# A change to a kernel

A Trainium2 kernel in Tile for eight cores. Each change is traced through the code before it is run; then its result is given, and at the end why.

## The inputs

From the reference program:

~~~python
kernel_name = 'mk_prb_d2_jaxref_r8_97765e'
~~~

The reference program's inputs, by name, type and shape, before any split over the cores:

~~~text
L0_attn_x: bfloat16 [4, 1024, 128]
L0_attn_wq: bfloat16 [128, 128]
L0_attn_aq: bfloat16 [16, 128]
L0_attn_bq: bfloat16 [128, 16]
L0_attn_wk: bfloat16 [128, 128]
L0_attn_ak: bfloat16 [16, 128]
L0_attn_bk: bfloat16 [128, 16]
L0_attn_wv: bfloat16 [128, 128]
L0_attn_av: bfloat16 [16, 128]
L0_attn_bv: bfloat16 [128, 16]
L0_attn_wo: bfloat16 [128, 128]
L0_attn_ao: bfloat16 [16, 128]
L0_attn_bo: bfloat16 [128, 16]
L0_ffn_Wr: bfloat16 [128, 8]
L0_ffn_W1: bfloat16 [8, 128, 512]
L0_ffn_W2: bfloat16 [8, 512, 128]
L0_ffn_W3: bfloat16 [8, 128, 512]
L1_attn_W: bfloat16 [768, 128]
L1_attn_b: bfloat16 [768]
L1_attn_Wd: bfloat16 [128, 256]
L1_ffn_gate_w: bfloat16 [128, 8]
L1_ffn_gate_b: bfloat16 [8]
L1_ffn_w1: bfloat16 [8, 128, 512]
L1_ffn_b1: bfloat16 [8, 512]
L1_ffn_w2: bfloat16 [8, 512, 128]
L1_ffn_b2: bfloat16 [8, 128]
~~~

## The kernel

This version passes the check below.

~~~python
import concourse.bass as bass
from concourse import mybir
from concourse.masks import make_identity
AF = mybir.ActivationFunctionType
ALU = mybir.AluOpType
BF = mybir.dt.bfloat16
F32 = mybir.dt.float32
U32 = mybir.dt.uint32
AX = mybir.AxisListType
ET = mybir.EngineType
GROUPS = [
    [(0, 0, 512)],
    [(1, 0, 448), (7, 448, 64)],
    [(2, 0, 384), (6, 384, 128)],
    [(3, 0, 320), (5, 320, 192)],
    [(4, 0, 256)],
]
def input_shard_spec():
    return {"L0_attn_x": (("core_a", "core_b"), None, None)}
def kernel(tc, ins, outs):
    nc = tc.nc
    V, S, G, T = nc.vector, nc.scalar, nc.gpsimd, nc.tensor
    with tc.sbuf_pool(name="cst", bufs=1) as cst, tc.sbuf_pool(name="wk", bufs=2) as wk:
        _body(tc, nc, V, S, G, T, cst, wk, ins, outs)
def _body(tc, nc, V, S, G, T, cst, wk, ins, outs):
    ins = {k: v[tuple(slice(None) for _ in v.shape)] for k, v in ins.items()}
    pid_sp = nc.sync.partition_id()
    x_all = cst.tile([128, 8, 128], BF, name="x_all")
    nc.sync.dma_start(out=x_all[:], in_=ins["L0_attn_x"].rearrange("b (p c) d -> p (b c) d", p=128))
    x_own = cst.tile([128, 4, 128], BF, name="x_own")
    xo_src = ins["L0_attn_x"].rearrange("b (m h r c) d -> (b h) m r (c d)", h=2, r=16, c=4)
    nc.sync.dma_start(out=x_own[:].rearrange("p c d -> p (c d)"), in_=xo_src[bass.ds(pid_sp % 2, 1)])
    w4 = cst.tile([128, 4, 128], BF, name="w4")
    a4 = cst.tile([16, 4, 128], BF, name="a4")
    b4 = cst.tile([128, 4, 16], BF, name="b4")
    for i, n in enumerate("qkvo"):
        nc.gpsimd.dma_start(out=w4[:, i, :], in_=ins["L0_attn_w" + n])
        nc.gpsimd.dma_start(out=a4[:, i, :], in_=ins["L0_attn_a" + n])
        nc.gpsimd.dma_start(out=b4[:, i, :], in_=ins["L0_attn_b" + n])
    wr_b = cst.tile([128, 2, 8], BF, name="wr_b")
    nc.sync.dma_start(out=wr_b[:, 0, :], in_=ins["L0_ffn_Wr"])
    nc.sync.dma_start(out=wr_b[:, 1, :], in_=ins["L1_ffn_gate_w"])
    W1 = cst.tile([128, 8, 512], BF, name="W1")
    W3 = cst.tile([128, 8, 512], BF, name="W3")
    W2 = cst.tile([128, 8, 4, 128], BF, name="W2")
    U1 = cst.tile([128, 8, 512], BF, name="U1")
    U2 = cst.tile([128, 8, 4, 128], BF, name="U2")
    for e in range(0, 8, 2):
        nc.sync.dma_start(out=W1[:, e:e + 2], in_=ins["L0_ffn_W1"][e:e + 2].rearrange("e d f -> d e f"))
        nc.sync.dma_start(out=W3[:, e:e + 2], in_=ins["L0_ffn_W3"][e:e + 2].rearrange("e d f -> d e f"))
        nc.sync.dma_start(out=W2[:, e:e + 2], in_=ins["L0_ffn_W2"][e:e + 2].rearrange("e (p b) d -> p e b d", b=4))
    wg = cst.tile([128, 6, 128], BF, name="wg")
    nc.sync.dma_start(out=wg[:], in_=ins["L1_attn_W"].rearrange("(k p) d -> p k d", p=128))
    wd = cst.tile([128, 256], BF, name="wd")
    nc.sync.dma_start(out=wd[:], in_=ins["L1_attn_Wd"])
    bg_b = cst.tile([128, 6], BF, name="bg_b")
    nc.sync.dma_start(out=bg_b[:], in_=ins["L1_attn_b"].rearrange("(k p) -> p k", p=128))
    gb_b = cst.tile([1, 8], BF, name="gb_b")
    nc.sync.dma_start(out=gb_b[:], in_=ins["L1_ffn_gate_b"].unsqueeze(0))
    b1_b = cst.tile([128, 8, 4], BF, name="b1_b")
    nc.sync.dma_start(out=b1_b[:], in_=ins["L1_ffn_b1"].rearrange("e (p b) -> p e b", b=4))
    b2_b = cst.tile([8, 128], BF, name="b2_b")
    nc.sync.dma_start(out=b2_b[:], in_=ins["L1_ffn_b2"])
    for e in range(0, 8, 4):
        nc.sync.dma_start(out=U1[:, e:e + 4], in_=ins["L1_ffn_w1"][e:e + 4].rearrange("e d f -> d e f"))
        nc.sync.dma_start(out=U2[:, e:e + 4], in_=ins["L1_ffn_w2"][e:e + 4].rearrange("e (p b) d -> p e b d", b=4))
    id_f = cst.tile([128, 128], F32, name="id_f")
    make_identity(nc, id_f[:])
    id_b = cst.tile([128, 128], BF, name="id_b")
    G.tensor_copy(id_b[:], id_f[:])
    msk2 = cst.tile([128, 2, 64], BF, name="msk2")
    G.memset(msk2[:], 1.0)
    G.affine_select(out=msk2[:], in_=msk2[:], pattern=[[64, 2], [1, 64]], compare_op=ALU.is_ge, fill=0.0, base=0, channel_multiplier=-1)
    kmask = cst.tile([128, 4], F32, name="kmask")
    V.reduce_sum(out=kmask[:], in_=id_f[:].rearrange("p (i j d) -> p j i d", j=4, d=8), axis=AX.XY)
    iota8 = cst.tile([128, 8], F32, name="iota8")
    G.iota(iota8[:], pattern=[[1, 8]], base=0, channel_multiplier=0, allow_small_or_imprecise_dtypes=True)
    vaug = cst.tile([128, 8, 4, 4, 32], BF, name="vaug")
    G.memset(vaug[:], 0.0)
    ones_j = cst.tile([128, 4, 32], BF, name="ones_j")
    G.memset(ones_j[:], 0.0)
    for j in range(4):
        G.memset(ones_j[:, j, 8 * j:8 * j + 8], 1.0)
    ones1 = cst.tile([1, 128], F32, name="ones1")
    G.memset(ones1[:], 1.0)
    pid_v = V.partition_id()
    h_v = pid_v % 2
    msk = cst.tile([128, 1, 64], BF, name="msk")
    V.tensor_copy(msk[:], msk2[:, bass.ds(h_v, 1), :])
    def ln_stats(x, n, name):
        st = wk.tile([128, 8, 6], F32, name="st", tag="st")
        mv = cst.tile([128, n, 2], F32, name=name + "mv")
        for c in range(n):
            V.bn_stats(out=st[:, c, :], in_=x[:, c, :])
        for c in range(n):
            V.bn_aggr(out=mv[:, c, :], in_=st[:, c, :])
        rs = cst.tile([128, n], F32, name=name + "rs")
        V.tensor_scalar(out=rs[:], in0=mv[:, :, 1], scalar1=1e-5, scalar2=None, op0=ALU.add)
        S.activation(rs[:], rs[:], AF.Ln)
        S.activation(rs[:], rs[:], AF.Exp, scale=-0.5)
        return mv, rs
    def ln_apply(out, x, mv, rs, n, engs):
        for c in range(n):
            engs[c % len(engs)].tensor_scalar(out=out[:, c, :], in0=x[:, c, :], scalar1=mv[:, c, 0:1], scalar2=rs[:, c:c + 1], op0=ALU.subtract, op1=ALU.mult)
    def own_xnT(psp, xn, name):
        pt = psp.tile([128, 4, 128], F32, name="pt", tag="m")
        for c in range(4):
            T.transpose(pt[:, c, :], xn[:, c, :], id_f[:])
        o32 = cst.tile([128, 512], F32, name=name + "32")
        o16 = cst.tile([128, 512], BF, name=name + "16")
        V.tensor_copy(o16[:].rearrange("d (p c) -> d c p", c=4), pt[:])
        S.copy(o32[:].rearrange("d (p c) -> d c p", c=4), pt[:])
        return o32, o16
    def router(psp, x32, wr, name, bias=None, eps=False):
        lg = psp.tile([128, 4, 8], F32, name="lg", tag="m")
        for c in range(4):
            T.matmul(lg[:, c, :], lhsT=x32[:, c::4], rhs=wr, start=True, stop=bias is None)
            if bias is not None:
                T.matmul(lg[:, c, :], lhsT=ones1[:], rhs=bias, start=False, stop=True)
        l = cst.tile([128, 4, 8], F32, name=name + "l")
        V.tensor_copy(l[:], lg[:])
        mx = cst.tile([128, 4, 8], F32, name=name + "mx")
        ix = cst.tile([128, 4, 8], U32, name=name + "ix")
        for c in range(4):
            V.max(out=mx[:, c, :], in_=l[:, c, :])
        for c in range(4):
            V.max_index(out=ix[:, c, :], in_max=mx[:, c, :], in_values=l[:, c, :])
        ixf = cst.tile([128, 4, 2], F32, name=name + "ixf")
        V.tensor_copy(ixf[:], ix[:, :, 0:2])
        ex = cst.tile([128, 4, 8], F32, name=name + "ex")
        V.tensor_tensor(out=ex[:], in0=mx[:], in1=mx[:, :, 0:1].broadcast_to([128, 4, 8]), op=ALU.subtract)
        S.activation(ex[:], ex[:], AF.Exp)
        den = cst.tile([128, 4, 1], F32, name=name + "den")
        V.tensor_tensor(out=den[:], in0=ex[:, :, 0:1], in1=ex[:, :, 1:2], op=ALU.add)
        if eps:
            sm = cst.tile([128, 4, 1], F32, name=name + "sm")
            V.reduce_sum(out=sm[:], in_=ex[:], axis=AX.X)
            V.scalar_tensor_tensor(out=den[:], in0=sm[:], scalar=1e-9, in1=den[:], op0=ALU.mult, op1=ALU.add)
        V.reciprocal(den[:], den[:])
        w = cst.tile([128, 4, 2], F32, name=name + "w")
        V.tensor_tensor(out=w[:], in0=ex[:, :, 0:2], in1=den[:].broadcast_to([128, 4, 2]), op=ALU.mult)
        cb = cst.tile([128, 4, 8], F32, name=name + "cb")
        cb2 = cst.tile([128, 4, 8], F32, name=name + "cb2")
        io = iota8[:].unsqueeze(1).broadcast_to([128, 4, 8])
        for k, t in ((0, cb), (1, cb2)):
            V.tensor_tensor(out=t[:], in0=io, in1=ixf[:, :, k:k + 1].broadcast_to([128, 4, 8]), op=ALU.is_equal)
            V.tensor_tensor(out=t[:], in0=t[:], in1=w[:, :, k:k + 1].broadcast_to([128, 4, 8]), op=ALU.mult)
        V.tensor_tensor(out=cb[:], in0=cb[:], in1=cb2[:], op=ALU.add)
        return cb
    acc = cst.tile([128, 4, 128], F32, name="acc")
    with tc.manual_schedule(engines={ET.Activation}):
        S.preload_act_table_set("natural_log_exp_and_others")
        with tc.psum_pool(name="psA", bufs=1) as psA:
            mv, rs = ln_stats(x_own, 4, "o")
            xn = cst.tile([128, 4, 128], F32, name="xn")
            ln_apply(xn, x_own, mv, rs, 4, [V])
            xo32, xo16 = own_xnT(psA, xn, "xo")
            wr = cst.tile([128, 2, 8], F32, name="wr")
            V.tensor_copy(wr[:], wr_b[:])
            cb = router(psA, xo32, wr[:, 0, :], "r0")
            mva, rsa = ln_stats(x_all, 8, "a")
            xna = cst.tile([128, 8, 128], BF, name="xna")
            ln_apply(xna, x_all, mva, rsa, 8, [V, G])
            pta = psA.tile([128, 8, 128], BF, name="pta", tag="m")
            for c in range(8):
                T.transpose(pta[:, c, :], xna[:, c, :], id_b[:])
            xaT = cst.tile([128, 1024], BF, name="xaT")
            V.tensor_copy(xaT[:].rearrange("d (p c) -> d c p", c=8), pta[:])
            bt = psA.tile([16, 4, 128], BF, name="bt", tag="m")
            for i in range(4):
                T.transpose(bt[:, i, :], b4[:, i, :], id_b[:])
            bT = cst.tile([16, 4, 128], BF, name="bT")
            V.tensor_scalar(out=bT[:], in0=bt[:], scalar1=1.0 / 16, scalar2=None, op0=ALU.mult)
            wt = psA.tile([128, 4, 128], F32, name="wt", tag="m")
            for i in range(4):
                T.matmul(wt[:, i, :], lhsT=w4[:, i, :], rhs=id_b[:], start=True, stop=False)
                T.matmul(wt[:, i, :], lhsT=a4[:, i, :], rhs=bT[:, i, :], start=False, stop=True)
            WT = cst.tile([128, 4, 128], BF, name="WT")
            V.tensor_copy(WT[:], wt[:])
            pq = psA.tile([128, 512], F32, name="pq", tag="hg", bufs=5)
            T.matmul(pq[:], lhsT=WT[:, 0, :], rhs=xo16[:], start=True, stop=True)
            QT = cst.tile([128, 512], BF, name="QT")
            V.tensor_copy(QT[:], pq[:])
            KT = cst.tile([128, 1024], BF, name="KT")
            for n in range(2):
                pk = psA.tile([128, 512], F32, name="pk", tag="hg", bufs=5)
                T.matmul(pk[:], lhsT=WT[:, 1, :], rhs=xaT[:, 512 * n:512 * n + 512], start=True, stop=True)
                V.tensor_copy(KT[:, 512 * n:512 * n + 512], pk[:])
            KTm = cst.tile([128, 4, 1024], BF, name="KTm")
            for j in range(4):
                V.tensor_scalar(out=KTm[:, j, :], in0=KT[:], scalar1=kmask[:, j:j + 1], scalar2=None, op0=ALU.mult)
            for n in range(2):
                pv = psA.tile([128, 4, 128], F32, name="pv", tag="hg", bufs=5)
                for k in range(4):
                    kb = 4 * n + k
                    T.matmul(pv[:, k, :], lhsT=xaT[:, 128 * kb:128 * kb + 128], rhs=WT[:, 2, :], start=True, stop=True)
                pvr = pv[:].rearrange("p k (i j d) -> p k i j d", j=4, d=8)
                for j in range(4):
                    V.tensor_copy(vaug[:, 4 * n:4 * n + 4, j, :, 8 * j:8 * j + 8], pvr[:, :, :, j, :])
            for e in range(8):
                y = psA.tile([128, 4, 128], F32, name="y", tag="y", bufs=2)
                for f in range(4):
                    ph = psA.tile([128, 512], F32, name="ph", tag="hg", bufs=5)
                    T.matmul(ph[:], lhsT=W1[:, e, f::4], rhs=xo16[:], start=True, stop=True)
                    pg = psA.tile([128, 512], F32, name="pg", tag="hg", bufs=5)
                    T.matmul(pg[:], lhsT=W3[:, e, f::4], rhs=xo16[:], start=True, stop=True)
                    sl = wk.tile([128, 512], BF, name="sl", tag="sl", bufs=4)
                    S.activation(sl[:], ph[:], AF.Silu)
                    ac = wk.tile([128, 512], BF, name="ac", tag="ac", bufs=4)
                    V.tensor_tensor(out=ac[:], in0=sl[:], in1=pg[:], op=ALU.mult)
                    for c in range(4):
                        T.matmul(y[:, c, :], lhsT=ac[:, c::4], rhs=W2[:, e, f, :], start=f == 0 and c == 0, stop=f == 3 and c == 3, skip_group_check=True)
                for c in range(4):
                    V.scalar_tensor_tensor(out=acc[:, c, :], in0=y[:, c, :], scalar=cb[:, c, e:e + 1], in1=x_own[:, c, :] if e == 0 else acc[:, c, :], op0=ALU.mult, op1=ALU.add)
        with tc.psum_pool(name="psB", bufs=1) as psB:
            ctx = psB.tile([128, 512], F32, name="ctx", tag="ctx")
            den = psB.tile([128, 512], F32, name="den", tag="den")
            for j in range(4):
                for gi, grp in enumerate(GROUPS):
                    wid = grp[-1][1] + grp[-1][2]
                    P = wk.tile([128, 4, 512], BF, name="P", tag="P", bufs=3)
                    for i2 in range(2):
                        sc = psB.tile([128, 2, 512], F32, name="sc", tag="sc", bufs=2)
                        for ii in range(2):
                            i = 2 * i2 + ii
                            for kb, off, n in grp:
                                T.matmul(sc[:, ii, off:off + n], lhsT=KTm[32 * i:32 * i + 32, j, 128 * kb:128 * kb + 128], rhs=QT[32 * i:32 * i + 32, 512 - n:512], start=True, stop=True)
                        S.activation(P[:, 2 * i2:2 * i2 + 2, 0:wid], sc[:, :, 0:wid], AF.Exp, bias=-25.0, scale=1.0 / 8.0 ** 0.5)
                    for kb, off, n in grp:
                        G.tensor_tensor(out=P[:, :, off:off + 64], in0=P[:, :, off:off + 64], in1=msk[:].broadcast_to([128, 4, 64]), op=ALU.mult)
                    first, last = (j == 0 and gi == 0), (j == 3 and gi == 4)
                    for kb, off, n in grp:
                        for i in range(4):
                            T.matmul(ctx[32 * i:32 * i + 32, 512 - n:512], lhsT=vaug[:, kb, j, i, :], rhs=P[:, i, off:off + n], start=first, stop=last, skip_group_check=True)
                        for i in range(4):
                            T.matmul(den[32 * i:32 * i + 32, 512 - n:512], lhsT=ones_j[:, j, :], rhs=P[:, i, off:off + n], start=first, stop=last, skip_group_check=True)
            S.preload_act_table_set("natural_log_exp_and_others")
            rden = cst.tile([128, 512], F32, name="rden")
            V.reciprocal(rden[:], den[:])
            cn = cst.tile([128, 512], BF, name="cn")
            V.tensor_tensor(out=cn[:], in0=rden[:], in1=ctx[:], op=ALU.mult)
            po = psB.tile([128, 4, 128], F32, name="po", tag="m")
            for c in range(4):
                T.matmul(po[:, c, :], lhsT=cn[:, c::4], rhs=WT[:, 3, :], start=True, stop=True)
            x1 = cst.tile([128, 4, 128], F32, name="x1")
            V.tensor_tensor(out=x1[:], in0=acc[:], in1=po[:], op=ALU.add)
        with tc.psum_pool(name="psC", bufs=1) as psC:
            wgp = psC.tile([128, 6, 128], BF, name="wgp", tag="m")
            for k in range(6):
                T.transpose(wgp[:, k, :], wg[:, k, :], id_b[:])
            WgT = cst.tile([128, 6, 128], BF, name="WgT")
            V.tensor_copy(WgT[:], wgp[:])
            wdp = psC.tile([128, 2, 128], BF, name="wdp", tag="m")
            for k in range(2):
                T.transpose(wdp[:, k, :], wd[:, 128 * k:128 * k + 128], id_b[:])
            WdT = cst.tile([128, 2, 128], BF, name="WdT")
            V.tensor_scalar(out=WdT[:], in0=wdp[:], scalar1=0.5, scalar2=None, op0=ALU.mult)
            bgh = cst.tile([128, 6], F32, name="bgh")
            V.tensor_scalar(out=bgh[:], in0=bg_b[:], scalar1=0.5, scalar2=None, op0=ALU.mult)
            bgp = cst.tile([128, 6], F32, name="bgp")
            V.tensor_scalar(out=bgp[:], in0=bg_b[:], scalar1=0.5, scalar2=None, op0=ALU.add)
            gbf = cst.tile([1, 8], F32, name="gbf")
            V.tensor_copy(gbf[:], gb_b[:])
            b1f = cst.tile([128, 8, 4], F32, name="b1f")
            V.tensor_copy(b1f[:], b1_b[:])
            b2f = cst.tile([8, 128], F32, name="b2f")
            V.tensor_copy(b2f[:], b2_b[:])
            mv1, rs1 = ln_stats(x1, 4, "n1")
            xn1 = cst.tile([128, 4, 128], F32, name="xn1")
            ln_apply(xn1, x1, mv1, rs1, 4, [V])
            xp32, xp16 = own_xnT(psC, xn1, "xp")
            cb1 = router(psC, xp32, wr[:, 1, :], "r1", bias=gbf[:], eps=True)
            Ft = cst.tile([128, 2, 512], F32, name="Ft")
            Ut = cst.tile([128, 2, 512], F32, name="Ut")
            for g in range(2):
                zs = []
                for k in range(3):
                    z = psC.tile([128, 512], F32, name="z", tag="hg", bufs=4)
                    T.matmul(z[:], lhsT=WgT[:, 2 * k + g, :], rhs=xp16[:], start=True, stop=True)
                    t = wk.tile([128, 512], F32, name="t", tag="t%d" % k)
                    S.activation(t[:], z[:], AF.Tanh, bias=bgh[:, 2 * k + g:2 * k + g + 1], scale=0.5)
                    zs.append((z, t))
                V.tensor_scalar(out=Ft[:, g, :], in0=zs[0][1][:], scalar1=0.5, scalar2=0.5, op0=ALU.mult, op1=ALU.add)
                sg = wk.tile([128, 512], F32, name="sg", tag="sg")
                V.tensor_scalar(out=sg[:], in0=zs[2][1][:], scalar1=0.5, scalar2=0.5, op0=ALU.mult, op1=ALU.add)
                V.scalar_tensor_tensor(out=sg[:], in0=zs[2][0][:], scalar=bgp[:, 4 + g:5 + g], in1=sg[:], op0=ALU.add, op1=ALU.max)
                V.scalar_tensor_tensor(out=Ut[:, g, :], in0=zs[1][1][:], scalar=1.0, in1=sg[:], op0=ALU.add, op1=ALU.mult)
            Fs = cst.tile([128, 2, 8], F32, name="Fs")
            V.tensor_copy(Fs[:], Ft[:, :, 0::64])
            ex = cst.tile([128, 2, 2, 8], F32, name="ex")
            Fr = Ft[:].rearrange("p g (m r) -> p g m r", r=64)
            for g in range(2):
                V.tensor_reduce(out=ex[:, 1, g, :], in_=Fr[:, g], axis=AX.X, op=ALU.mult)
            V.memset(Ft[:, :, 0::64], 0.0)
            hl = cst.tile([128, 2, 512], F32, name="hl")
            for g in range(2):
                V.tensor_tensor_scan(out=hl[:, g, :], data0=Ft[:, g, :], data1=Ut[:, g, :], initial=0.0, op0=ALU.mult, op1=ALU.add)
            V.tensor_copy(ex[:, 0], hl[:, :, 63::64])
            exg = cst.tile([128, 8, 32], F32, name="exg")
            with tc.collective(replica_groups=[list(range(8))], shared_outs=[exg[:]], sems=1) as cc:
                (recv,) = cc.sems
                cc.remote_dma_broadcast_einops(exg[:], ex[:].rearrange("p a g m -> p (a g m)"), remote_sem=recv, repeat="R p f -> S p R f")
                cc.wait_inc(recv, 16, acquire=[exg[:]])
            seq = cst.tile([128, 2, 2, 8, 2], F32, name="seq")
            pr = exg[:].rearrange("p (b h) f -> p b h f", h=2)[:, bass.ds(pid_v // 2, 1)]
            V.tensor_copy(seq[:].rearrange("p a g m h -> p h (a g m)"), pr.rearrange("p b h f -> p (b h) f"))
            C = cst.tile([128, 2, 17], F32, name="C")
            V.memset(C[:], 1.0)
            for g in range(2):
                V.tensor_tensor_scan(out=C[:, g, 1:17], data0=seq[:, 1, g].rearrange("p m h -> p (m h)"), data1=seq[:, 0, g].rearrange("p m h -> p (m h)"), initial=1.0, op0=ALU.mult, op1=ALU.add)
            car = cst.tile([128, 2, 8], F32, name="car")
            V.tensor_tensor(out=car[:].unsqueeze(3), in0=C[:, :, 0:16].rearrange("p g (m h) -> p g m h", h=2)[:, :, :, bass.ds(h_v, 1)], in1=Fs[:].unsqueeze(3), op=ALU.mult)
            V.tensor_tensor(out=Ut[:, :, 0::64], in0=Ut[:, :, 0::64], in1=car[:], op=ALU.add)
            hb = cst.tile([128, 2, 512], BF, name="hb")
            for g in range(2):
                V.tensor_tensor_scan(out=hb[:, g, :], data0=Ft[:, g, :], data1=Ut[:, g, :], initial=0.0, op0=ALU.mult, op1=ALU.add)
            for e in range(8):
                y = psC.tile([128, 4, 128], F32, name="y", tag="y", bufs=2)
                for f in range(4):
                    ph = psC.tile([128, 512], F32, name="ph", tag="hg", bufs=4)
                    T.matmul(ph[:], lhsT=U1[:, e, f::4], rhs=xp16[:], start=True, stop=True)
                    ac = wk.tile([128, 512], BF, name="ac", tag="ac", bufs=4)
                    S.activation(ac[:], ph[:], AF.Gelu, bias=b1f[:, e, f:f + 1])
                    for c in range(4):
                        T.matmul(y[:, c, :], lhsT=ac[:, c::4], rhs=U2[:, e, f, :], start=f == 0 and c == 0, stop=f == 3 and c == 3, skip_group_check=True)
                for c in range(4):
                    V.scalar_tensor_tensor(out=x1[:, c, :], in0=y[:, c, :], scalar=cb1[:, c, e:e + 1], in1=x1[:, c, :], op0=ALU.mult, op1=ALU.add)
            cbp = psC.tile([8, 4, 128], F32, name="cbp", tag="m")
            for c in range(4):
                T.transpose(cbp[:, c, :], cb1[:, c, :], id_f[:])
            cbT = cst.tile([8, 4, 128], F32, name="cbT")
            V.tensor_copy(cbT[:], cbp[:])
            pz = psC.tile([128, 4, 128], F32, name="pz", tag="z")
            for c in range(4):
                T.matmul(pz[:, c, :], lhsT=cbT[:, c, :], rhs=b2f[:], start=True, stop=False)
                for g in range(2):
                    T.matmul(pz[:, c, :], lhsT=hb[:, g, c::4], rhs=WdT[:, g, :], start=False, stop=g == 1)
            ob = cst.tile([128, 512], BF, name="ob")
            V.tensor_tensor(out=ob[:], in0=x1[:].rearrange("p c d -> p (c d)"), in1=pz[:].rearrange("p c d -> p (c d)"), op=ALU.add)
            og = cst.tile([128, 8, 512], BF, name="og")
            with tc.collective(replica_groups=[list(range(8))], shared_outs=[og[:]], sems=1) as cc:
                (recv,) = cc.sems
                cc.remote_dma_broadcast_einops(og[:], ob[:], remote_sem=recv, repeat="R p f -> S p R f")
                cc.wait_inc(recv, 16, acquire=[og[:]])
            ov = outs[0].rearrange("b (m h r c) d -> b h m r (c d)", h=2, r=16, c=4)
            for b in range(4):
                for h in range(2):
                    [nc.sync, nc.scalar][h].dma_start(out=ov[b, h], in_=og[:, 2 * b + h, :])
~~~

## The check

Each version is built for the chip and then run in the instruction-level simulator with its race detector on. The run must end, and the outputs must be finite and agree with the reference within bounds. A version can fail by a data race, a semaphore race, a deadlock, NaN or inf, wrong values, a read of memory that it has not written, or a refusal by the build. The simulator fills memory that was never written with NaN and refuses most reads of bytes that still belong to an earlier tile. Tile gives a tile its slot at its first write; tiles of one tag take their slots in the order in which the code first writes them, while other ready work may be reordered; a deadlock over slots is found when the kernel is built. The race detector takes semaphore waits and drains, with what follows from them, as order. Queue order serves between TensorE's matmuls and transposes, except in the row-tile case below; on another engine it does not order a compute instruction's write after an earlier compute instruction's read, whatever the distance. It also counts as data races, when nothing orders them, two engines on one PSUM bank and 32-partition quadrant, reads included; two matmuls from different row tiles of one tiling mode into one bank and quadrant; and two Pool instructions in which different Q7 cores both read or both write the same 16 partitions, the cores being counted from each operand's start partition. A wait on an engine's compute instruction covers its earlier compute instructions. Most reads of SBUF or PSUM bytes last written under another tensor's name are refused, padding included.

## Change 1, to the kernel above

~~~diff
--- before.py
+++ after.py
@@ -26,18 +26,18 @@
     ins = {k: v[tuple(slice(None) for _ in v.shape)] for k, v in ins.items()}
     pid_sp = nc.sync.partition_id()
     x_all = cst.tile([128, 8, 128], BF, name="x_all")
-    nc.sync.dma_start(out=x_all[:], in_=ins["L0_attn_x"].rearrange("b (p c) d -> p (b c) d", p=128))
     x_own = cst.tile([128, 4, 128], BF, name="x_own")
-    xo_src = ins["L0_attn_x"].rearrange("b (m h r c) d -> (b h) m r (c d)", h=2, r=16, c=4)
-    nc.sync.dma_start(out=x_own[:].rearrange("p c d -> p (c d)"), in_=xo_src[bass.ds(pid_sp % 2, 1)])
     w4 = cst.tile([128, 4, 128], BF, name="w4")
     a4 = cst.tile([16, 4, 128], BF, name="a4")
     b4 = cst.tile([128, 4, 16], BF, name="b4")
-    for i, n in enumerate("qkvo"):
-        nc.gpsimd.dma_start(out=w4[:, i, :], in_=ins["L0_attn_w" + n])
+    wr_b = cst.tile([128, 2, 8], BF, name="wr_b")
+    nc.scalar.dma_start(out=x_all[:], in_=ins["L0_attn_x"].rearrange("b (p c) d -> p (b c) d", p=128))
+    xo_src = ins["L0_attn_x"].rearrange("b (m h r c) d -> (b h) m r (c d)", h=2, r=16, c=4)
+    nc.sync.dma_start(out=x_own[:].rearrange("p c d -> p (c d)"), in_=xo_src[bass.ds(pid_sp % 2, 1)])
+    for i, n in enumerate("kqvo"):
+        nc.gpsimd.dma_start(out=b4[:, i, :], in_=ins["L0_attn_b" + n])
+        nc.sync.dma_start(out=w4[:, i, :], in_=ins["L0_attn_w" + n])
         nc.gpsimd.dma_start(out=a4[:, i, :], in_=ins["L0_attn_a" + n])
-        nc.gpsimd.dma_start(out=b4[:, i, :], in_=ins["L0_attn_b" + n])
-    wr_b = cst.tile([128, 2, 8], BF, name="wr_b")
     nc.sync.dma_start(out=wr_b[:, 0, :], in_=ins["L0_ffn_Wr"])
     nc.sync.dma_start(out=wr_b[:, 1, :], in_=ins["L1_ffn_gate_w"])
     W1 = cst.tile([128, 8, 512], BF, name="W1")
@@ -53,14 +53,14 @@
     nc.sync.dma_start(out=wg[:], in_=ins["L1_attn_W"].rearrange("(k p) d -> p k d", p=128))
     wd = cst.tile([128, 256], BF, name="wd")
     nc.sync.dma_start(out=wd[:], in_=ins["L1_attn_Wd"])
+    gb_b = cst.tile([1, 8], BF, name="gb_b")
+    nc.sync.dma_start(out=gb_b[:], in_=ins["L1_ffn_gate_b"].unsqueeze(0))
+    b2_b = cst.tile([8, 128], BF, name="b2_b")
+    nc.sync.dma_start(out=b2_b[:], in_=ins["L1_ffn_b2"])
     bg_b = cst.tile([128, 6], BF, name="bg_b")
     nc.sync.dma_start(out=bg_b[:], in_=ins["L1_attn_b"].rearrange("(k p) -> p k", p=128))
-    gb_b = cst.tile([1, 8], BF, name="gb_b")
-    nc.sync.dma_start(out=gb_b[:], in_=ins["L1_ffn_gate_b"].unsqueeze(0))
     b1_b = cst.tile([128, 8, 4], BF, name="b1_b")
     nc.sync.dma_start(out=b1_b[:], in_=ins["L1_ffn_b1"].rearrange("e (p b) -> p e b", b=4))
-    b2_b = cst.tile([8, 128], BF, name="b2_b")
-    nc.sync.dma_start(out=b2_b[:], in_=ins["L1_ffn_b2"])
     for e in range(0, 8, 4):
         nc.sync.dma_start(out=U1[:, e:e + 4], in_=ins["L1_ffn_w1"][e:e + 4].rearrange("e d f -> d e f"))
         nc.sync.dma_start(out=U2[:, e:e + 4], in_=ins["L1_ffn_w2"][e:e + 4].rearrange("e (p b) d -> p e b d", b=4))
@@ -68,6 +68,10 @@
     make_identity(nc, id_f[:])
     id_b = cst.tile([128, 128], BF, name="id_b")
     G.tensor_copy(id_b[:], id_f[:])
+    perm = cst.tile([128, 2, 128], BF, name="perm")
+    G.memset(perm[:], 0.0)
+    for k in range(2):
+        G.tensor_copy(perm[:, k, :].rearrange("p (i jj r) -> p i jj r", jj=2, r=16)[:, :, :, 0:8], id_b[:].rearrange("p (i k jj d) -> p k i jj d", k=2, jj=2, d=8)[:, k])
     msk2 = cst.tile([128, 2, 64], BF, name="msk2")
     G.memset(msk2[:], 1.0)
     G.affine_select(out=msk2[:], in_=msk2[:], pattern=[[64, 2], [1, 64]], compare_op=ALU.is_ge, fill=0.0, base=0, channel_multiplier=-1)
@@ -77,10 +81,9 @@
     G.iota(iota8[:], pattern=[[1, 8]], base=0, channel_multiplier=0, allow_small_or_imprecise_dtypes=True)
     vaug = cst.tile([128, 8, 4, 4, 32], BF, name="vaug")
     G.memset(vaug[:], 0.0)
-    ones_j = cst.tile([128, 4, 32], BF, name="ones_j")
-    G.memset(ones_j[:], 0.0)
     for j in range(4):
-        G.memset(ones_j[:, j, 8 * j:8 * j + 8], 1.0)
+        o = 16 * (j % 2) + 8
+        G.memset(vaug[:, :, j, :, o:o + 8], 1.0)
     ones1 = cst.tile([1, 128], F32, name="ones1")
     G.memset(ones1[:], 1.0)
     pid_v = V.partition_id()
@@ -111,8 +114,9 @@
         V.tensor_copy(o16[:].rearrange("d (p c) -> d c p", c=4), pt[:])
         S.copy(o32[:].rearrange("d (p c) -> d c p", c=4), pt[:])
         return o32, o16
-    def router(psp, x32, wr, name, bias=None, eps=False):
-        lg = psp.tile([128, 4, 8], F32, name="lg", tag="m")
+    def router(psp, x32, wr, name, bias=None, eps=False, use_tanh=False, lg=None):
+        if lg is None:
+            lg = psp.tile([128, 4, 8], F32, name="lg", tag="m")
         for c in range(4):
             T.matmul(lg[:, c, :], lhsT=x32[:, c::4], rhs=wr, start=True, stop=bias is None)
             if bias is not None:
@@ -129,7 +133,14 @@
         V.tensor_copy(ixf[:], ix[:, :, 0:2])
         ex = cst.tile([128, 4, 8], F32, name=name + "ex")
         V.tensor_tensor(out=ex[:], in0=mx[:], in1=mx[:, :, 0:1].broadcast_to([128, 4, 8]), op=ALU.subtract)
-        S.activation(ex[:], ex[:], AF.Exp)
+        if use_tanh:
+            S.activation(ex[:], ex[:], AF.Tanh, scale=0.5)
+            om = cst.tile([128, 4, 8], F32, name=name + "om")
+            V.tensor_scalar(out=om[:], in0=ex[:], scalar1=-1.0, scalar2=1.0, op0=ALU.mult, op1=ALU.add)
+            V.reciprocal(om[:], om[:])
+            V.scalar_tensor_tensor(out=ex[:], in0=ex[:], scalar=1.0, in1=om[:], op0=ALU.add, op1=ALU.mult)
+        else:
+            S.activation(ex[:], ex[:], AF.Exp)
         den = cst.tile([128, 4, 1], F32, name=name + "den")
         V.tensor_tensor(out=den[:], in0=ex[:, :, 0:1], in1=ex[:, :, 1:2], op=ALU.add)
         if eps:
@@ -147,103 +158,194 @@
             V.tensor_tensor(out=t[:], in0=t[:], in1=w[:, :, k:k + 1].broadcast_to([128, 4, 8]), op=ALU.mult)
         V.tensor_tensor(out=cb[:], in0=cb[:], in1=cb2[:], op=ALU.add)
         return cb
-    acc = cst.tile([128, 4, 128], F32, name="acc")
-    with tc.manual_schedule(engines={ET.Activation}):
+    cbd = nc.dram_tensor("cbd", [8, 512], F32)
+    with tc.manual_schedule(engines={ET.Activation, ET.PE}):
         S.preload_act_table_set("natural_log_exp_and_others")
-        with tc.psum_pool(name="psA", bufs=1) as psA:
+        with tc.psum_pool(name="psB", bufs=1) as psB:
+            def bank(name, shape=(128, 512), dt=F32):
+                return psB.tile(list(shape), dt, name=name, tag="hg", bufs=3)
+            mva, rsa = ln_stats(x_all, 8, "a")
+            xna = cst.tile([128, 8, 128], BF, name="xna")
+            ln_apply(xna, x_all, mva, rsa, 8, [V, V, G])
             mv, rs = ln_stats(x_own, 4, "o")
             xn = cst.tile([128, 4, 128], F32, name="xn")
-            ln_apply(xn, x_own, mv, rs, 4, [V])
-            xo32, xo16 = own_xnT(psA, xn, "xo")
-            wr = cst.tile([128, 2, 8], F32, name="wr")
-            V.tensor_copy(wr[:], wr_b[:])
-            cb = router(psA, xo32, wr[:, 0, :], "r0")
-            mva, rsa = ln_stats(x_all, 8, "a")
-            xna = cst.tile([128, 8, 128], BF, name="xna")
-            ln_apply(xna, x_all, mva, rsa, 8, [V, G])
-            pta = psA.tile([128, 8, 128], BF, name="pta", tag="m")
-            for c in range(8):
-                T.transpose(pta[:, c, :], xna[:, c, :], id_b[:])
-            xaT = cst.tile([128, 1024], BF, name="xaT")
-            V.tensor_copy(xaT[:].rearrange("d (p c) -> d c p", c=8), pta[:])
-            bt = psA.tile([16, 4, 128], BF, name="bt", tag="m")
+            ln_apply(xn, x_own, mv, rs, 4, [V, G])
+            S.preload_act_table_set("exp_and_others")
+            bt = bank("bt", (16, 4, 128), BF)
             for i in range(4):
                 T.transpose(bt[:, i, :], b4[:, i, :], id_b[:])
             bT = cst.tile([16, 4, 128], BF, name="bT")
             V.tensor_scalar(out=bT[:], in0=bt[:], scalar1=1.0 / 16, scalar2=None, op0=ALU.mult)
-            wt = psA.tile([128, 4, 128], F32, name="wt", tag="m")
+            wt = bank("wt", (128, 4, 128))
             for i in range(4):
                 T.matmul(wt[:, i, :], lhsT=w4[:, i, :], rhs=id_b[:], start=True, stop=False)
                 T.matmul(wt[:, i, :], lhsT=a4[:, i, :], rhs=bT[:, i, :], start=False, stop=True)
             WT = cst.tile([128, 4, 128], BF, name="WT")
-            V.tensor_copy(WT[:], wt[:])
-            pq = psA.tile([128, 512], F32, name="pq", tag="hg", bufs=5)
-            T.matmul(pq[:], lhsT=WT[:, 0, :], rhs=xo16[:], start=True, stop=True)
+            S.copy(WT[:], wt[:])
+            pta = bank("pta", (128, 8, 128), BF)
+            for c in range(8):
+                T.transpose(pta[:, c, :], xna[:, c, :], id_b[:])
+            xaT = cst.tile([128, 1024], BF, name="xaT")
+            xaTr = xaT[:].rearrange("d (p c) -> d c p", c=8)
+            V.tensor_copy(xaTr[:, 0:4], pta[:, 0:4])
+            S.copy(xaTr[:, 4:8], pta[:, 4:8])
+            pt = bank("pt", (128, 4, 128))
+            for c in range(4):
+                T.transpose(pt[:, c, :], xn[:, c, :], id_f[:])
+            xo32 = cst.tile([128, 512], F32, name="xo32")
+            xo16 = cst.tile([128, 512], BF, name="xo16")
+            V.tensor_copy(xo16[:].rearrange("d (p c) -> d c p", c=4), pt[:])
+            S.copy(xo32[:].rearrange("d (p c) -> d c p", c=4), pt[:])
+            KT = cst.tile([128, 1024], BF, name="KT")
+            KTm = cst.tile([128, 4, 1024], BF, name="KTm")
+            for n in range(2):
+                pk = bank("pk")
+                T.matmul(pk[:], lhsT=WT[:, 0, :], rhs=xaT[:, 512 * n:512 * n + 512], start=True, stop=True)
+                V.tensor_copy(KT[:, 512 * n:512 * n + 512], pk[:])
+                V.tensor_scalar(out=KTm[:, 0, 512 * n:512 * n + 512], in0=KT[:, 512 * n:512 * n + 512], scalar1=kmask[:, 0:1], scalar2=None, op0=ALU.mult)
+            pq = bank("pq")
+            T.matmul(pq[:], lhsT=WT[:, 1, :], rhs=xo16[:], start=True, stop=True)
             QT = cst.tile([128, 512], BF, name="QT")
-            V.tensor_copy(QT[:], pq[:])
-            KT = cst.tile([128, 1024], BF, name="KT")
+            S.copy(QT[:], pq[:])
             for n in range(2):
-                pk = psA.tile([128, 512], F32, name="pk", tag="hg", bufs=5)
-                T.matmul(pk[:], lhsT=WT[:, 1, :], rhs=xaT[:, 512 * n:512 * n + 512], start=True, stop=True)
-                V.tensor_copy(KT[:, 512 * n:512 * n + 512], pk[:])
-            KTm = cst.tile([128, 4, 1024], BF, name="KTm")
-            for j in range(4):
-                V.tensor_scalar(out=KTm[:, j, :], in0=KT[:], scalar1=kmask[:, j:j + 1], scalar2=None, op0=ALU.mult)
-            for n in range(2):
-                pv = psA.tile([128, 4, 128], F32, name="pv", tag="hg", bufs=5)
+                pv = bank("pv", (128, 4, 128))
                 for k in range(4):
                     kb = 4 * n + k
                     T.matmul(pv[:, k, :], lhsT=xaT[:, 128 * kb:128 * kb + 128], rhs=WT[:, 2, :], start=True, stop=True)
                 pvr = pv[:].rearrange("p k (i j d) -> p k i j d", j=4, d=8)
                 for j in range(4):
-                    V.tensor_copy(vaug[:, 4 * n:4 * n + 4, j, :, 8 * j:8 * j + 8], pvr[:, :, :, j, :])
-            for e in range(8):
-                y = psA.tile([128, 4, 128], F32, name="y", tag="y", bufs=2)
-                for f in range(4):
-                    ph = psA.tile([128, 512], F32, name="ph", tag="hg", bufs=5)
-                    T.matmul(ph[:], lhsT=W1[:, e, f::4], rhs=xo16[:], start=True, stop=True)
-                    pg = psA.tile([128, 512], F32, name="pg", tag="hg", bufs=5)
-                    T.matmul(pg[:], lhsT=W3[:, e, f::4], rhs=xo16[:], start=True, stop=True)
-                    sl = wk.tile([128, 512], BF, name="sl", tag="sl", bufs=4)
-                    S.activation(sl[:], ph[:], AF.Silu)
-                    ac = wk.tile([128, 512], BF, name="ac", tag="ac", bufs=4)
-                    V.tensor_tensor(out=ac[:], in0=sl[:], in1=pg[:], op=ALU.mult)
+                    o = 16 * (j % 2)
+                    V.tensor_copy(vaug[:, 4 * n:4 * n + 4, j, :, o:o + 8], pvr[:, :, :, j, :])
+            for j in range(1, 4):
+                V.tensor_scalar(out=KTm[:, j, :], in0=KT[:], scalar1=kmask[:, j:j + 1], scalar2=None, op0=ALU.mult)
+            wr = cst.tile([128, 2, 8], F32, name="wr")
+            V.tensor_copy(wr[:], wr_b[:])
+            y = psB.tile([128, 4, 128], F32, name="y", tag="y")
+            units = [(j, gi, i) for j in range(4) for gi in range(5) for i in range(4)]
+            sct, Pt, ctxs = {}, {}, {}
+            def score(u):
+                j, gi, i = units[u]
+                sc = psB.tile([128, 512], F32, name="sc", tag="sc", bufs=3)
+                for kb, off, n in GROUPS[gi]:
+                    T.matmul(sc[:, off:off + n], lhsT=KTm[32 * i:32 * i + 32, j, 128 * kb:128 * kb + 128], rhs=QT[32 * i:32 * i + 32, 512 - n:512], start=True, stop=True)
+                sct[u] = sc
+            def expo(u):
+                j, gi, i = units[u]
+                if i == 0:
+                    Pt[(j, gi)] = wk.tile([128, 4, 512], BF, name="P", tag="P", bufs=5)
+                P = Pt[(j, gi)]
+                wid = GROUPS[gi][-1][1] + GROUPS[gi][-1][2]
+                S.activation(P[:, i, 0:wid], sct.pop(u)[:, 0:wid], AF.Exp, bias=-25.0, scale=1.0 / 8.0 ** 0.5)
+                if i == 3:
+                    for kb, off, n in GROUPS[gi]:
+                        G.tensor_tensor(out=P[:, :, off:off + 64], in0=P[:, :, off:off + 64], in1=msk[:].broadcast_to([128, 4, 64]), op=ALU.mult)
+            cds = []
+            def pv_group(q):
+                j, gi = divmod(q, 5)
+                P = Pt.pop((j, gi))
+                if j % 2 == 0 and gi == 0:
+                    ctxs[j // 2] = psB.tile([128, 512], F32, name="ctx", tag="ctx")
+                ctx = ctxs[j // 2]
+                first, last = (j % 2 == 0 and gi == 0), (j % 2 == 1 and gi == 4)
+                for kb, off, n in GROUPS[gi]:
+                    for i in range(4):
+                        T.matmul(ctx[32 * i:32 * i + 32, 512 - n:512], lhsT=vaug[:, kb, j, i, :], rhs=P[:, i, off:off + n], start=first, stop=last, skip_group_check=True)
+                if last:
+                    cd = cst.tile([128, 512], F32, name="cd%d" % (j // 2))
+                    V.tensor_copy(cd[:], ctx[:])
+                    cds.append(cd)
+            hts, acs, xcs = {}, {}, {}
+            def xc(e):
+                cB = wk.tile([128, 512], F32, name="cB", tag="cB", bufs=8)
+                nc.sync.dma_start(out=cB[:], in_=cbd[e:e + 1, :].partition_broadcast(128).rearrange("p o l -> p (o l)"))
+                xcs[e] = cst.tile([128, 512], BF, name="xc%d" % e)
+                G.tensor_tensor(out=xcs[e][:], in0=xo32[:], in1=cB[:], op=ALU.mult)
+            def ffn_hg(b):
+                e, f = divmod(b, 4)
+                ph = bank("ph")
+                T.matmul(ph[:], lhsT=W1[:, e, f::4], rhs=xo16[:], start=True, stop=True)
+                pg = bank("pg")
+                T.matmul(pg[:], lhsT=W3[:, e, f::4], rhs=xcs[e][:], start=True, stop=True)
+                hts[b] = (ph, pg)
+            def ffn_act(b):
+                ph, pg = hts.pop(b)
+                t = wk.tile([128, 512], F32, name="t", tag="tt", bufs=3)
+                S.activation(t[:], ph[:], AF.Tanh, scale=0.5)
+                u = wk.tile([128, 512], F32, name="u", tag="uu", bufs=2)
+                V.scalar_tensor_tensor(out=u[:], in0=t[:], scalar=1.0, in1=ph[:], op0=ALU.add, op1=ALU.mult)
+                ac = wk.tile([128, 512], BF, name="ac", tag="ac", bufs=5)
+                V.tensor_tensor(out=ac[:], in0=u[:], in1=pg[:], op=ALU.mult)
+                acs[b] = ac
+            def ffn_y(b):
+                e, f = divmod(b, 4)
+                ac = acs.pop(b)
+                for c in range(4):
+                    T.matmul(y[:, c, :], lhsT=ac[:, c::4], rhs=W2[:, e, f, :], start=b == 0 and c == 0, stop=False, skip_group_check=True)
+            NU, START, LA = len(units), 16, 2
+            for u in range(LA):
+                score(u)
+            lgt = psB.tile([128, 4, 8], F32, name="lgt", tag="hg", bufs=3)
+            cb = router(psB, xo32, wr[:, 0, :], "r0", lg=lgt)
+            cbT_p = bank("cbT_p", (8, 4, 128))
+            pvq, nb, ny = 0, 0, 0
+            for u in range(NU):
+                if u + LA < NU:
+                    score(u + LA)
+                if u == 6:
                     for c in range(4):
-                        T.matmul(y[:, c, :], lhsT=ac[:, c::4], rhs=W2[:, e, f, :], start=f == 0 and c == 0, stop=f == 3 and c == 3, skip_group_check=True)
+                        T.transpose(cbT_p[:, c, :], cb[:, c, :], id_f[:])
+                    cbT0 = cst.tile([8, 512], F32, name="cbT0")
+                    V.tensor_scalar(out=cbT0[:].rearrange("e (p c) -> e c p", c=4), in0=cbT_p[:], scalar1=0.5, scalar2=None, op0=ALU.mult)
+                    nc.sync.dma_start(out=cbd[:, :], in_=cbT0[:])
+                    for e in range(8):
+                        xc(e)
+                expo(u)
+                if u >= START and (u - START) % 2 == 0 and nb < 32:
+                    ffn_hg(nb)
+                    if nb >= 1:
+                        ffn_act(nb - 1)
+                    nb += 1
+                    if nb >= 4:
+                        ffn_y(ny)
+                        ny += 1
+                if u % 4 == 3 and u >= 11:
+                    pv_group(pvq)
+                    pvq += 1
+            while nb < 32:
+                ffn_hg(nb)
+                ffn_act(nb - 1)
+                nb += 1
+            ffn_act(31)
+            while pvq < 20:
+                pv_group(pvq)
+                pvq += 1
+            cns = []
+            for k in range(2):
+                dt_ = bank("dt_", (128, 4, 8))
                 for c in range(4):
-                    V.scalar_tensor_tensor(out=acc[:, c, :], in0=y[:, c, :], scalar=cb[:, c, e:e + 1], in1=x_own[:, c, :] if e == 0 else acc[:, c, :], op0=ALU.mult, op1=ALU.add)
-        with tc.psum_pool(name="psB", bufs=1) as psB:
-            ctx = psB.tile([128, 512], F32, name="ctx", tag="ctx")
-            den = psB.tile([128, 512], F32, name="den", tag="den")
-            for j in range(4):
-                for gi, grp in enumerate(GROUPS):
-                    wid = grp[-1][1] + grp[-1][2]
-                    P = wk.tile([128, 4, 512], BF, name="P", tag="P", bufs=3)
-                    for i2 in range(2):
-                        sc = psB.tile([128, 2, 512], F32, name="sc", tag="sc", bufs=2)
-                        for ii in range(2):
-                            i = 2 * i2 + ii
-                            for kb, off, n in grp:
-                                T.matmul(sc[:, ii, off:off + n], lhsT=KTm[32 * i:32 * i + 32, j, 128 * kb:128 * kb + 128], rhs=QT[32 * i:32 * i + 32, 512 - n:512], start=True, stop=True)
-                        S.activation(P[:, 2 * i2:2 * i2 + 2, 0:wid], sc[:, :, 0:wid], AF.Exp, bias=-25.0, scale=1.0 / 8.0 ** 0.5)
-                    for kb, off, n in grp:
-                        G.tensor_tensor(out=P[:, :, off:off + 64], in0=P[:, :, off:off + 64], in1=msk[:].broadcast_to([128, 4, 64]), op=ALU.mult)
-                    first, last = (j == 0 and gi == 0), (j == 3 and gi == 4)
-                    for kb, off, n in grp:
-                        for i in range(4):
-                            T.matmul(ctx[32 * i:32 * i + 32, 512 - n:512], lhsT=vaug[:, kb, j, i, :], rhs=P[:, i, off:off + n], start=first, stop=last, skip_group_check=True)
-                        for i in range(4):
-                            T.matmul(den[32 * i:32 * i + 32, 512 - n:512], lhsT=ones_j[:, j, :], rhs=P[:, i, off:off + n], start=first, stop=last, skip_group_check=True)
+                    T.matmul(dt_[:, c, :], lhsT=cds[k][:, 128 * c:128 * c + 128], rhs=id_f[:, 8::16], start=True, stop=True)
+                rd = cst.tile([128, 4, 8], F32, name="rd%d" % k)
+                V.reciprocal(rd[:], dt_[:])
+                rb = bank("rb")
+                for c in range(4):
+                    T.matmul(rb[:, 128 * c:128 * c + 128], lhsT=rd[:, c, :].unsqueeze(2).broadcast_to([128, 8, 16]), rhs=id_f[:], start=True, stop=True)
+                cn = cst.tile([128, 512], BF, name="cn%d" % k)
+                V.tensor_tensor(out=cn[:], in0=cds[k][:], in1=rb[:], op=ALU.mult)
+                cns.append(cn)
+            wop = bank("wop", (128, 2, 128))
+            for k in range(2):
+                T.matmul(wop[:, k, :], lhsT=perm[:, k, :], rhs=WT[:, 3, :], start=True, stop=True)
+            Wo = cst.tile([128, 2, 128], BF, name="Wo")
+            S.copy(Wo[:], wop[:])
+            while ny < 32:
+                ffn_y(ny)
+                ny += 1
+            for k in range(2):
+                for c in range(4):
+                    T.matmul(y[:, c, :], lhsT=cns[k][:, c::4], rhs=Wo[:, k, :], start=False, stop=k == 1 and c == 3, skip_group_check=True)
             S.preload_act_table_set("natural_log_exp_and_others")
-            rden = cst.tile([128, 512], F32, name="rden")
-            V.reciprocal(rden[:], den[:])
-            cn = cst.tile([128, 512], BF, name="cn")
-            V.tensor_tensor(out=cn[:], in0=rden[:], in1=ctx[:], op=ALU.mult)
-            po = psB.tile([128, 4, 128], F32, name="po", tag="m")
-            for c in range(4):
-                T.matmul(po[:, c, :], lhsT=cn[:, c::4], rhs=WT[:, 3, :], start=True, stop=True)
             x1 = cst.tile([128, 4, 128], F32, name="x1")
-            V.tensor_tensor(out=x1[:], in0=acc[:], in1=po[:], op=ALU.add)
+            V.tensor_tensor(out=x1[:], in0=x_own[:], in1=y[:], op=ALU.add)
         with tc.psum_pool(name="psC", bufs=1) as psC:
             wgp = psC.tile([128, 6, 128], BF, name="wgp", tag="m")
             for k in range(6):
@@ -269,7 +371,8 @@
             xn1 = cst.tile([128, 4, 128], F32, name="xn1")
             ln_apply(xn1, x1, mv1, rs1, 4, [V])
             xp32, xp16 = own_xnT(psC, xn1, "xp")
-            cb1 = router(psC, xp32, wr[:, 1, :], "r1", bias=gbf[:], eps=True)
+            S.preload_act_table_set("gelu_and_others")
+            cb1 = router(psC, xp32, wr[:, 1, :], "r1", bias=gbf[:], eps=True, use_tanh=True)
             Ft = cst.tile([128, 2, 512], F32, name="Ft")
             Ut = cst.tile([128, 2, 512], F32, name="Ut")
             for g in range(2):
~~~

### Trace

1. The hunks, in order.
- Loads: `x_all` moves to the scalar queue and `w4` to sync. The loop runs over "kqvo", so slot 0 is k and slot 1 is q. Small loads are reordered.
- `perm` is added (512 B). `ones_j` goes, and ones are written into `vaug` at `o = 16*(j%2)+8`.
- `router` gains `use_tanh` and `lg`.
- `cbd`, a DRAM tensor [8, 512], is added. PE joins Activation in `manual_schedule`.
- psA and the old psB merge. Tags are `hg` (3), `y` (1), `sc` (3) and `ctx` (1). SBUF tags are `P` 5, `cB` 8, `tt` 3, `uu` 2 and `ac` 5.
- The FFN gate folds into `xcs[e]`, silu becomes tanh, and denominators ride in `ctx`.
- psC: preload of `gelu_and_others`, and tanh in the second router.

2. PSUM space. 3+1+3+1 = 8 banks, each tile at most 2 KiB: `bank("pta", (128, 8, 128), BF)` is 8·128·2 = 2048 B. This fills PSUM exactly. psC opens after psB closes and uses m 1, hg 4, y 2, z 1 = 8.

3. SBUF space. The total is near the limit, so it is added in bytes, small tiles rounded to 32 B.
- `cst` up to `msk`: 59104. Attention and FFN tiles (`KTm` 8192, `xc` 8192, `cd` 4096 and the rest): 41952. Routers: 1888. psC tiles: 35264. Together 138208.
- `wk`: st 384, P 20480, cB 16384, tt 6144, uu 4096, ac 5120, t0–t2 12288, sg 4096: 68992.
- Sum 207200, against about 208 KiB. It fits by about 5,600 B.

4. Weight order. `WT[:, 0, :]` feeds `pk` and `WT[:, 1, :]` feeds `pq`. With "kqvo" these are K and Q; v stays 2 and o stays 3. Consistent.

5. `ctx` layout. For j=0, V goes to 0:8 and ones to 8:16; for j=1, 16:24 and 24:32; the rest is memset zero. `first` is true at gi=0, whose one entry has n=512, so each quadrant's `start` covers all columns before narrower groups add. Each i owns one quadrant, so no `start` clears another's bits. j=2 reopens `ctx` with one slot; its first matmul waits for the copy to `cd0`.

6. Normalisation. `id_f[:, 8::16]` picks rows 8, 24, ..., 120, which are the denominators of the 8 heads. `dt_` is [128 tokens, 8]. `rb[m, tok] = rd[tok, m//16]`, with M = 8·16 = 128. Could the stationary operand with step 0 be refused? It is an SBUF pattern of two free dims, within what an operand can encode; no printed line forbids it. Denominator rows of `cn` become 1. `perm[:, k]` puts 1 at p = 32i+16k+8jj+d, column 32i+16jj+d, zero elsewhere, so `Wo` is zero for those rows. Values are right.

7. FFN algebra. silu(h) = 0.5·h·(1+tanh(h/2)). `u = (t+1)*ph`, `ac = u*pg`, and pg comes from `xo32 * cB` with cB = 0.5·cb. W3 has no bias, so folding the gate before it is linear. `cbT0` is laid out "e (p c)" like `xo32`. `y` starts only at b==0, c==0; clear bits make the other columns overwrite first. `x1 = x_own + y` matches the old sum.

8. Loop by hand. Units: 80. FFN trips at u = 16, 18, ..., 78 are 32, so `while nb < 32` does not run. `ffn_y` runs in trips with nb ≥ 4 afterwards: 29, leaving 29–31 for the end. `pv_group` runs at u = 11, 15, ..., 79: 18, leaving two.
- hg: ph0, pg0, ph1 fill three slots; pg1 waits for ph0, freed by the tanh of block 0 and its vector reader. That tanh sits on Activation behind `expo(18)`, whose score was issued at u=16 on PE, ahead of pg1. No cycle.
- Middle, u=40: ph12 and pg12, then act 11 and y(9). ac 10 and 11 stay live, below 5.
- End: act 31 makes ac 31 while 29 and 30 wait; ac 26 was read earlier. `dt_` follows, its slot freed by reads already issued.
- sc: score(u+2) uses the slot of unit u-1, read by expo(u-1). P(q) is written at u=4q when pv up to q-3 is issued; at most a few are live.
- `cbT_p` is named before the loop and first written at u=6, before ph0, so tag order holds.

9. Bank conflicts. Can two row tiles meet in one bank? Each `sc` tile belongs to one i, in its own bank, and reuse waits for the exponential. `pta` and `pt` are read by vector and scalar; the tile tracker serialises two engines on one bank. Vector ops on `u`, `ac`, `cn` and `x1` each have one PSUM input. Pool touches only SBUF, among it `xo32`, `cB`, `P`.

10. DRAM bounce. `nc.sync.dma_start(out=cbd[:, :], in_=cbT0[:])` is followed by eight reads of `cbd[e:e + 1, :]`. The Trainium skill says DMAs on one queue are not ordered for a read after a write; a wait on the first's semaphore is needed. `cbd` comes from `nc.dram_tensor`, not a pool. Does the dependency hook see it? Dependencies are recorded per instruction from access history and all semaphores are generated; whether a raw DRAM tensor is included is not printed. The accesses are plain tensor views both through the same handle, so a wait is plausible, not proven.

11. psC. PE now follows program order: wgp, wdp, pt, lg, z, ph, y, cbp, pz. Activation follows the same dataflow, so no cycle. The tag `ac` is asked with 4 there and 5 earlier, in the same pool; the builder's treatment is not shown. Router tanh: (1+t)/(1-t) = exp(x), with 1-t between 1 and 2 since x ≤ 0, so no division by zero. Tanh after the `gelu_and_others` preload: a back-end pass puts in a load where a function is missing from the set.

12. Weighing. No printed line gives a certain fault. The riskiest new access is the read of `cbd` after its write, closed only if the recorded write `out=cbd[:, :]` yields a semaphore wait; a miss would be a DRAM race. Next come the mixed `ac` counts at build. The forecast is that the version passes.

Verdict before the run: it passes the check (chance of passing: 64 in 100).

### Result

The version was refused by the build.

~~~text
   AssertionError: matmul: the stationary operand (lhsT) lowers to [[32, 128], [1, 8], [0, 16]], which must be a [K, M] pattern with exactly one free dimension (got 3 dims including the partition dim); slice or rearrange lhsT so its free dims merge (the compiler back end: "RHS AP can only have one free dimension")
~~~

## Trying a fix

The message refuses a matmul whose `lhsT` lowers to [[32, 128], [1, 8], [0, 16]]: one partition dim and two free dims, where exactly one is allowed. Only the `rb` matmul fits. `rd` is [128, 4, 8], so a row holds 32 elements; `rd[:, c, :]` gives [1, 8], and `.unsqueeze(2).broadcast_to([128, 8, 16])` adds [0, 16]. Steps 1 and 0 cannot merge into one run of 128. Step 6 looked at this operand and let it through. Change 1 brought the line in. A repair can supply the 16 repeats in memory, as one run of 128 columns per `c`. A vector copy does that, since vector operands may have several free dims. Tag `tt` already has [128, 512] F32 slots, idle by then, so SBUF does not grow. No other printed stationary operand has two free dims.

~~~diff
--- before.py
+++ after.py
@@ -327,7 +327,9 @@
                 rd = cst.tile([128, 4, 8], F32, name="rd%d" % k)
                 V.reciprocal(rd[:], dt_[:])
+                rdx = wk.tile([128, 4, 128], F32, name="rdx", tag="tt", bufs=3)
+                V.tensor_copy(rdx[:].rearrange("p c (h r) -> p c h r", r=16), rd[:].unsqueeze(3).broadcast_to([128, 4, 8, 16]))
                 rb = bank("rb")
                 for c in range(4):
-                    T.matmul(rb[:, 128 * c:128 * c + 128], lhsT=rd[:, c, :].unsqueeze(2).broadcast_to([128, 8, 16]), rhs=id_f[:], start=True, stop=True)
+                    T.matmul(rb[:, 128 * c:128 * c + 128], lhsT=rdx[:, c, :], rhs=id_f[:], start=True, stop=True)
                 cn = cst.tile([128, 512], BF, name="cn%d" % k)
                 V.tensor_tensor(out=cn[:], in0=cds[k][:], in1=rb[:], op=ALU.mult)
~~~

`rdx[:, c, :]` is [128, 128] with one free dim of step 1, and it holds rd[tok, m//16], so `rb` keeps its values. Tag `tt` stays at 3 slots of 2048 B; the earlier holders were read by vector instructions issued before, so no slot cycle appears. The refusal hid all later lines: the `ac` tag with 5 and then 4 bufs, the SBUF total and the order of the `cbd` accesses may each still fail. Passing is somewhat likelier than not. Chance of passing: 60 in 100.

The patched version was refused by the build.

~~~text
   AssertionError: In a pool, same tags must have the same bufs, align_bytes and offset, but bufs 4 != 5 or align_bytes 32 != 32 or offset None != None for ac
~~~

### A second try, on top of the first

The first fault is gone: the build no longer names `lhsT`, and a second fault that it hid now shows. The message says that tiles of one tag in one pool must agree in bufs, and that for `ac` 4 meets 5; align_bytes (32 and 32) and offset (None and None) agree. Step 11 saw this pair and step 12 ranked it as a risk. Change 1 asks `ac` with 5 in `ffn_act`; the Gelu loop, whose line it left alone, still asks 4 from the same pool `wk`. The repair can make the counts equal. Raising the Gelu line to 5 keeps the depth that the change chose, and the slots are shared, so no bytes are added. The other tags of `wk`, among them `tt` with 3 twice, and those of each PSUM pool agree.

~~~diff
--- before.py
+++ after.py
@@ -425,5 +425,5 @@
                     ph = psC.tile([128, 512], F32, name="ph", tag="hg", bufs=4)
                     T.matmul(ph[:], lhsT=U1[:, e, f::4], rhs=xp16[:], start=True, stop=True)
-                    ac = wk.tile([128, 512], BF, name="ac", tag="ac", bufs=4)
+                    ac = wk.tile([128, 512], BF, name="ac", tag="ac", bufs=5)
                     S.activation(ac[:], ph[:], AF.Gelu, bias=b1f[:, e, f:f + 1])
                     for c in range(4):
~~~

Both requests for `ac` now say 5 bufs, so the tag test is met. The trace counted `ac` at 5120 B, which is five slots of 1024 B, so its SBUF sum of 207200 B stands. Further slots only loosen the Gelu loop. Scheduling and the run were not reached yet: a slot cycle over `hg`, an SBUF total above the estimate, or an unordered read of `cbd` could still show. Passing is the likelier outcome. Chance of passing: 68 in 100.

The patched version passed the check.

The run confirms that both refusals are gone and that the outputs agree in the simulator; the patched version was not run on a chip. It cures both faults and adds only the order of the copy: its data, and the wait of `rdx` for the last use of the `tt` slot that it takes over. It gives up only the read of `rd` without a copy: each `k` now has one more vector instruction. Lowering the request in `ffn_act` to 4 would also have made the counts equal, at the price of the change's depth. Neither the need for 5 slots nor a count of 4 in both places was tested.

## Why change 1 failed

The rule for the first fault comes from the message: a stationary operand is `[K, M]` with exactly one free dimension. Two free dims merge only if the outer step equals the inner count times the inner step, and a repeat behind a moving dim never meets that. Before the change no operand of this form existed: `den` was summed with `ones_j[:, j, :]` as `lhsT`, already spread over the rows of `ctx`, so no reciprocal had to be broadcast through the PE.

The rule for the second fault comes from the message of the second build: one tag in one pool has one bufs count, and likewise one align_bytes and one offset. Before the change both FFN loops asked `ac` alike. Both rules are tests at build time, so neither refused version yielded a program.

The trace in hindsight. Step 6 reached the right line and asked the right question, whether a stationary operand with a step of 0 could be refused. It closed with "within what an operand can encode; no printed line forbids it". That took the general operand encoding as the limit for `lhsT` and treated a missing rule as permission. The step even counted "two free dims", which is the figure the builder rejects.

The printed code gave a hint. Every other `lhsT` has one free dimension after slicing: `ac[:, c::4]`, `W1[:, e, f::4]`, `vaug[:, kb, j, i, :]`, `cns[k][:, c::4]`. The broadcast was the only stationary operand of a new form, yet step 12 did not rank it among the risks, and its forecast of a pass was false.

Step 11 saw the mixed `ac` counts and step 12 ranked them second; the run after the first try shows that they are refused on their own. The trace was right to raise them but left them open. Step 10's doubt about `cbd` was no fault in this check: the patched version keeps that write and its reads and passes. The trip counts in step 8 recount correctly.

To carry over. When a change builds a matmul's `lhsT` from `unsqueeze` and `broadcast_to`, write out its [step, count] pairs and check that the free dims merge into one; a repeat of step 0 behind a step of 1 does not. When it changes the bufs of a tag, change every request for that tag in the pool.
